# A change to a kernel

A Trainium2 kernel in raw Bass. Each change is traced through the code before it is run; then its result is given, and at the end why.

## The inputs

From the reference program:

~~~python
kernel_name = 'mk_decoder_postln_d1_seqx_r2_7bffa7'
~~~

The reference program's inputs, by name, type and shape:

~~~text
x: float32 [8, 512, 512]
ctx_1024: float32 [8, 512, 512]
mask_1_bf0: bool [1]
L0_attn_Wq: float32 [512, 512]
L0_attn_bq: float32 [512]
L0_attn_Wk: float32 [512, 512]
L0_attn_bk: float32 [512]
L0_attn_Wv: float32 [512, 512]
L0_attn_bv: float32 [512]
L0_attn_W0: float32 [512, 512]
L0_attn_b0: float32 [512]
L0_xattn_Wq: float32 [512, 512]
L0_xattn_Wk: float32 [512, 512]
L0_xattn_Wv: float32 [512, 512]
L0_xattn_Wo: float32 [512, 512]
L0_ffn_Win: float32 [512, 64]
L0_ffn_bin_: float32 [64]
L0_ffn_W1: float32 [64, 16]
L0_ffn_b1: float32 [64, 16]
L0_ffn_W2: float32 [64, 16]
L0_ffn_b2: float32 [64]
L0_ffn_Wout: float32 [64, 512]
L0_ffn_bout: float32 [512]
~~~

## The kernel

This version passes the check below. Parts that the changes do not touch are left out, as marked.

~~~python
from contextlib import ExitStack
import concourse.bass as bass
import numpy as np
from concourse import mybir
from concourse.alu_op_type import AluOpType as ALU
F32 = mybir.dt.float32
F32R = mybir.dt.float32r
ACT = mybir.ActivationFunctionType
AX = mybir.AxisListType
B, S, D = 8, 512, 512
H = 16
HD = D // H
P = 128
KT = D // P
QT = S // P
NGRP = 4
NC = 4
STEPS = NGRP * KT
LEAD = 6
EPS = 1e-5
M, INNER = 64, 16
FT = M * INNER // P
# ... lines 23 to 26 left out
        before, each = self.counts[name]
        return k if self.b is None else self.b * each + (before + k)
    def later(self, name, k, back):
        before, _ = self.counts[name]
# ... lines 31 to 35 left out
def attention_layer(nc, rope, source, second, resid, weights, out_dram, sums_dram, consts):
    wq_d, wk_d, wv_d, wo_d, bq_d, bk_d, bv_d, bo_d, table_d = weights
# ... lines 38 to 45 left out
    lead = []
    for s in range(LEAD):
        lead += max_slots(s)[:2] + ([("mt", 0)] if s == 4 else []) + max_slots(s)[2:]
    turn = [] if rope else [("turn", t) for t in range(QT)]
    att = []
    for n in range(STEPS):
        s = n + LEAD
        ms = max_slots(s) if s < H else []
        att += ms[:2] + ([("mt", (n + 2) // 4)] if n in (2, 6, 10) else []) + ms[2:]
    X0 = ring_order(turn + lead)
    X1 = ring_order(att + turn + lead)
    X2 = ring_order(att)
    nsplit = 4 if rope else 8
    COUNTS = {
# ... lines 60 to 66 stand in the diff
    with ctx:
        def sb(name, shape, dt=F32):
            return ctx.enter_context(nc.sbuf_tensor(("self_" if rope else "cross_") + name, shape, dt))
        def sem(name):
            return ctx.enter_context(nc.semaphore(("self_" if rope else "cross_") + name))
        Wh = [sb(f"w{n}_hi", [P, KT, D], F32R) for n in "qkv"]
        Wl = [sb(f"w{n}_lo", [P, KT, D], F32R) for n in "qkv"]
        Wo = sb("wo", [P, NGRP, D])
        qstk = sb("q_stack", [P, H, S], F32R)
        kstk = sb("k_stack", [P, H, S], F32R)
        xh = sb("x_hi", [P, KT, S], F32R)
        xl = sb("x_lo", [P, KT, S], F32R)
        O = sb("o", [P, NGRP, S])
        V = sb("v", [P, QT, D])
# ... lines 81 to 86 stand in the diff
        ssum = sb("ssum", [P, S])
        rsum = sb("rsum", [P, 16])
        rbc = sb("rbc", [P, S])
        bo = sb("bo", [P, D])
        ident = sb("ident", [P, P])
        ones = sb("ones", [P, 32])
# ... lines 93 to 98 stand in the diff
        st = sb("bn_stats", [P, 6])
        mv = sb("bn_mv", [P, 2, 2])
        lns = sb("ln_small", [P, 2, 4])
        G = [ctx.enter_context(nc.psum_tensor(f"{'self' if rope else 'cross'}_g{i}", [P, 512], F32)) for i in range(4)]
        X = [ctx.enter_context(nc.psum_tensor(f"{'self' if rope else 'cross'}_x{i}", [P, 512], F32)) for i in range(2)]
        OP = ctx.enter_context(nc.psum_tensor(f"{'self' if rope else 'cross'}_o_acc", [P, 512], F32))
        SP_ = ctx.enter_context(nc.psum_tensor(f"{'self' if rope else 'cross'}_s_acc", [P, 512], F32))
        def x_tile(at, k):
            return X[(k + (0 if at.b is None else len(X0))) % 2]
        w_in = [sem(f"w_in{i}") for i in range(3)]
        small_in, wo_in = sem("small_in"), sem("wo_in")
        w_hi, w_lo = sem("w_hi"), sem("w_lo")
        const_ready, bo_sum, bo_ready, bvb_ready, bvo_copied = (
# ... lines 112 to 122 stand in the diff
        o_full, o_copied, s_full, s_copied = sem("o_full"), sem("o_copied"), sem("s_full"), sem("s_copied")
        spread_in, recip_done, recip_out, rbc_in, o_ready = (
            sem("spread_in"), sem("recip_done"), sem("recip_out"), sem("rbc_in"), sem("o_ready"))
        res_in = [sem("res_in0"), sem("res_in1")]
# ... lines 127 to 133 stand in the diff
            for i, w in enumerate((wq_d, wk_d, wv_d)):
                sp.dma_start(prob[:, i], w).then_inc(w_in[i], 16)
                if i == 0:
# ... lines 137 to 142 stand in the diff
                sp.dma_start(bo[:, :], bo_d).then_inc(small_in, 16)
            sp.dma_start(Wo[:, :, :], wo_d).then_inc(wo_in, 16)
            def load_stage(at, b, t):
                if rope:
                    sp.wait_ge(x_split, at("split", max(t - 1, 0)))
                elif t < 2:
                    sp.wait_ge(x_full, at("x", 0))
                else:
# ... lines 151 to 159 stand in the diff
                parts = ((part_hi, part_hi, part_lo), (part_hi, part_lo, part_hi))[which]
                for a in range(NGRP):
                    for r, part in enumerate(parts):
                        sp.dma_start(dst[32 * r:32 * r + 32, 4 * a:4 * a + 4, :].bitcast(F32),
                                     part[32 * a:32 * a + 32]).then_inc(stack_in[a], 16)
            def max_rows(at, a, k):
                sp.wait_ge(negmax_ready, at("negmax", k))
                for r in range(2):
                    sp.dma_start(qstk[96 + r:97 + r, 4 * a:4 * a + 4, :].bitcast(F32),
                                 negm_hl[:, r, :].bitcast(F32)).then_inc(max_rows_in, 16)
            def spread(at, g):
                sp.wait_ge(s_copied, at("group", g + 1))
                sp.dma_start(rsum[:, :], ssum[0:P:32, :]).then_inc(spread_in, 16)
# ... lines 173 to 175 left out
            def recip_load(at, g):
# ... lines 177 to 179 left out
                src = bass.AP(sums_dram.tensor, g * NC * S, [[S, NC], [0, 32], [1, S]])
                sp.dma_start(rbc[:, :], src).then_inc(rbc_in, 16)
            def load_res(at, b, t):
                if t >= 2:
                    sp.wait_ge(y_out[t % 2], at("tile_dma", 16))
                sp.dma_start(res[:, t % 2], resid[b, t]).then_inc(res_in[t % 2], 16)
            def store(at, b, t):
                sp.wait_ge(ln_out, at("tile", t + 1))
                sp.dma_start(out_dram[b, t], res[:, t % 2]).then_inc(y_out[t % 2], 16)
# ... lines 189 to 195 left out
                recip_store(at, 0)
                recip_load(at, 0)
                spread(at, 1)
                max_rows(at, 3, 3)
                recip_store(at, 1)
                recip_load(at, 1)
                if not last:
                    for t in range(2, 4):
                        load_stage(at, b + 1, t)
                spread(at, 2)
                recip_store(at, 2)
                recip_load(at, 2)
            def project(at, b, first):
# ... lines 209 to 238 stand in the diff
                    load_res(at, b - 1, 3)
                max_rows(at, 0, 1 if first else NGRP)
                if not first:
                    store(at, b - 1, 2)
                    store(at, b - 1, 3)
                for t in range(2):
                    if not first:
                        sp.wait_ge(y_out[t], at("tile_dma", 32))
                    load_res(at, b, t)
            at = At(COUNTS)
            for t in range(2, 4):
                load_stage(at, 0, t)
            sp.wait_ge(w_lo, 3)
# ... lines 252 to 261 left out
            for t in range(2):
                store(at, b, t)
            for t in range(2, 4):
                load_res(at, b, t)
            for t in range(2, 4):
                store(at, b, t)
            for t in range(2):
                sp.wait_ge(y_out[t], at("tile_dma", 32))
        @block.gpsimd
        def _(pool):
            pool.memset(ident[:, :], 0.0).then_inc(const_ready, 1)
            pool.memset(ones[:, :], 1.0).then_inc(const_ready, 1)
            pool.memset(half[:, :], -0.5).then_inc(const_ready, 1)
            pool.memset(minus[:, :], -1.0).then_inc(const_ready, 1)
            pool.memset(eps[:, :], EPS).then_inc(const_ready, 1)
            pool.wait_ge(const_ready, 5)
            pool.memset(kstk[96:128, :, :].bitcast(F32), 1.0).then_inc(const_ready, 1)
# ... lines 279 to 289 stand in the diff
                if rope:
                    pool.tensor_tensor(sl, sl, bo[:, :], ALU.add).then_inc(bias_added, 1)
                    pool.wait_ge(bias_added, at("tile", t + 1))
                pool.wait_ge(g_evac, at("g", order[("out", t)] + 1))
                pool.tensor_tensor(sl, sl, rout[:, :], ALU.add).then_inc(r_added, 1)
            def ln_scalars(at, t):
                s, m = lns[:, t % 2], mv[:, t % 2]
                k = 4 * t
                pool.wait_ge(ln_stats, at("tile", t + 1))
                if t >= 2:
                    pool.wait_ge(ln_out, at("tile", t - 1))
                pool.tensor_tensor(s[:, 0:1], m[:, 1:2], eps[:, :], ALU.add).then_inc(ln_small, 1)
                pool.tensor_tensor(s[:, 1:2], m[:, 0:1], minus[:, :], ALU.mult).then_inc(ln_small, 1)
# ... lines 303 to 305 left out
                pool.tensor_tensor(s[:, 3:4], s[:, 1:2], s[:, 2:3], ALU.mult).then_inc(ln_small, 1)
            def attention(at):
                for g in range(NGRP):
                    for c in range(NC):
                        for kt in (0, 1):
                            pool.wait_ge(g_evac, at("g", G1[("score", KT * g + kt, c)] + 1))
                        if c == 0 and g > 0:
                            pool.wait_ge(s_full, at("group", g))
                        pool.tensor_tensor(acc[:, c], prob[:, (KT * g) % 3, c], prob[:, (KT * g + 1) % 3, c],
                                           ALU.add).then_inc(acc_added, 1)
                    for c in range(NC):
                        pool.wait_ge(g_evac, at("g", G1[("score", KT * g + 2, c)] + 1))
                        pool.wait_ge(acc_added, at("acc", 8 * g + c + 1))
                        pool.tensor_tensor(acc[:, c], acc[:, c], prob[:, (KT * g + 2) % 3, c],
                                           ALU.add).then_inc(acc_added, 1)
# ... lines 321 to 327 stand in the diff
                    ln_scalars(at, 0)
# ... lines 329 to 335 stand in the diff
                    add_res(at, 3, order)
                    ln_scalars(at, 3)
            def acc_free(at):
                if rope:
                    pool.wait_ge(unit_split, at("unit", 2 * KT))
                else:
                    pool.wait_ge(x_split, at("split", KT))
            if rope:
                pool.wait_ge(small_in, 64)
                pool.wait_ge(bvo_copied, 1)
                pool.tensor_tensor(bo[:, :], bo[:, :], rout[:, :], ALU.add).then_inc(bo_ready, 1)
                pool.wait_ge(bo_ready, 1)
            at = At(COUNTS)
# ... lines 349 to 356 left out
            attention(at)
            for t in range(QT):
                add_res(at, t, G2)
                ln_scalars(at, t)
        @block.scalar
        def _(act):
            for i in range(3):
                act.wait_ge(w_in[i], 16)
                act.activation(Wh[i][:, :, :], prob[:, i], ACT.Identity).then_inc(w_hi, 1)
            def wait_g(at, k):
                act.wait_ge(g_full, at("g", k + 1))
            def unit(at, u, k):
                wait_g(at, k)
# ... lines 370 to 376 stand in the diff
                act.activation(V[:, t], G[k % 4][:, :], ACT.Copy).then_inc(g_evac, 1)
            def rout_copy(at, t, k):
                wait_g(at, k)
                if t:
                    act.wait_ge(r_added, at("tile", t))
                act.activation(rout[:, :], G[k % 4][:, :], ACT.Copy).then_inc(g_evac, 1)
            def normalised(at, t):
                act.wait_ge(ln_small, at("ln_small", 4 * t + 4))
                act.activation(res[:, t % 2], res[:, t % 2], ACT.Identity, bias=lns[:, t % 2, 3:4],
                               scale=lns[:, t % 2, 2:3]).then_inc(ln_out, 1)
            def copy_o(at, g):
                act.wait_ge(o_full, at("group", g + 1))
                act.activation(O[:, g], OP[:, :], ACT.Copy).then_inc(o_copied, 1)
# ... lines 390 to 392 left out
                    act.wait_ge(spread_in, at("group_dma", 16 * g))
                act.activation(ssum[:, :], SP_[:, :], ACT.Copy).then_inc(s_copied, 1)
            def attention(at):
                for a in range(NGRP):
                    act.wait_ge(stack_in[a], at("stack", 0))
                for n in range(STEPS):
                    for c in range(NC):
                        k = G1[("score", n, c)]
                        wait_g(at, k)
                        if n >= 3:
                            if c == 0:
                                act.wait_ge(p_used, at("p_used", n - 2))
                            g, kt = divmod(n - 3, KT)
# ... lines 406 to 414 stand in the diff
                    copy_o(at, 3)
                    act.wait_ge(p_used, at("p_used", STEPS))
                    act.wait_ge(acc_added, at("acc", 2 * H))
                unit(at, 0, order[("q", 0)])
                if not first:
                    copy_s(at, 3)
                for u in range(1, KT):
                    unit(at, u, order[("q", u)])
                if not first:
                    for t in range(2):
                        rout_copy(at, t, order[("out", t)])
                    normalised(at, 0)
                for u in range(KT):
                    unit(at, KT + u, order[("k", u)])
                    if not first and u == 1:
                        normalised(at, 1)
                for t in range(QT):
                    values(at, t, order[("v", t)])
                if not first:
                    rout_copy(at, 2, order[("out", 2)])
                    rout_copy(at, 3, order[("out", 3)])
# ... lines 436 to 439 left out
            if rope:
# ... lines 441 to 444 left out
            if rope:
# ... lines 446 to 451 left out
            attention(at)
            copy_o(at, 3)
            copy_s(at, 3)
            for t in range(QT):
                rout_copy(at, t, G2[("out", t)])
                normalised(at, t)
        @block.vector
        def _(dve):
            seq = [0]
            def link(ins):
                ins.then_inc(dve_seq, 1)
                seq[0] += 1
                dve.wait_ge(dve_seq, seq[0])
# ... lines 465 to 470 stand in the diff
                if i == 0 and rope:
                    dve.wait_ge(small_in, 64)
                    dve.wait_ge(const_ready, 7)
                    for a in range(NGRP):
                        dve.tensor_scalar(O[:, a, 0:P], ident[:, :], 0.0, bv[:, a:a + 1],
                                          ALU.mult, ALU.add).then_inc(bvb_ready, 1)
            def split_self(at, t):
                dve.wait_ge(stage_in[t % 2], at("stage", 16 * (t // 2 + 1)))
                link(dve.tensor_copy(xh[:, t], stage[:, t % 2]))
                dve.tensor_tensor(xl[:, t], stage[:, t % 2], xh[:, t], ALU.subtract).then_inc(x_split, 1)
            def split_turned(at, t, k):
                dve.wait_ge(x_full, at("x", k + 1))
                src = x_tile(at, k)[:, :].rearrange("p (k t) -> p k t", k=KT)
                hi, lo = xh[:, :, P * t:P * t + P], xl[:, :, P * t:P * t + P]
                link(dve.tensor_copy(hi, src))
                dve.tensor_tensor(lo, src, hi, ALU.subtract).then_inc(x_done, 1)
            def split_context(at, t):
                if t == 0:
# ... lines 489 to 507 stand in the diff
            def reduce(at, k, s, qt):
                a, c = divmod(s, NC)
                dve.wait_ge(x_full, at("x", k + 1))
                dve.reduce_max(mx[:, a % 2, 4 * c + qt:4 * c + qt + 1], x_tile(at, k)[:, :], AX.X).then_inc(x_done, 1)
            def negate(at, k, n):
                dve.wait_ge(x_full, at("x", k + 1))
                if at.later("max_rows", 32 * (n - 1), 0) or n > 1:
                    dve.wait_ge(max_rows_in, at("max_rows", 32 * (n - 1)))
                dve.tensor_scalar(negm[:, :], x_tile(at, k)[0:16, 0:P], -1.0, None, ALU.mult).then_inc(x_done, 1)
                dve.wait_ge(x_done, at("x", k + 1))
                link(dve.tensor_copy(negm_hl[:, 0], negm[:, :]))
                dve.tensor_tensor(negm_hl[:, 1], negm[:, :], negm_hl[:, 0], ALU.subtract).then_inc(negmax_ready, 1)
            def recip(at, g):
                dve.wait_ge(spread_in, at("group_dma", 16 * (g + 1)))
                dve.reciprocal(rsum[:, :], rsum[:, :]).then_inc(recip_done, 1)
            def scale_o(at, g):
                dve.wait_ge(rbc_in, at("group_dma", 16 * (g + 1)))
                dve.wait_ge(o_copied, at("group", g + 1))
                dve.tensor_tensor(O[:, g], O[:, g], rbc[:, :], ALU.mult).then_inc(o_ready, 1)
            def stats(at, t):
# ... lines 528 to 530 left out
                link(dve.bn_stats(st[:, :], res[:, t % 2]))
                dve.bn_aggr(mv[:, t % 2], st[:, :]).then_inc(ln_stats, 1)
            def attention(at, last):
                order = X2 if last else X1
                for n in range(STEPS):
                    s = n + LEAD
                    for qt in range(QT):
                        if s < H:
                            reduce(at, order[("max", s, qt)], s, qt)
                        if qt == 1:
                            if n in (2, 6, 10):
                                negate(at, order[("mt", (n + 2) // 4)], (n + 2) // 4)
                            if n in (7, 11, 15):
                                recip(at, n // 4 - 1)
                            if n in (9, 13):
                                scale_o(at, n // 4 - 2)
                    if n in (11, 12, 13, 14) and not last:
                        t = n - 11
                        if rope:
                            split_self(at, t)
                        else:
# ... lines 552 to 573 stand in the diff
                        if s == 4 and qt == 1:
                            negate(at, xorder[("mt", 0)], 1 if first else NGRP)
                    if not first and s in (2, 4):
                        stats(at, 2 if s == 2 else 3)
            at = At(COUNTS)
            for t in range(4):
                if rope:
                    split_self(at, t)
                else:
                    split_turned(at, t, X0[("turn", t)])
            project(at, True, G0, X0)
            with dve.Fori(0, B - 1) as b:
                restart()
                at = At(COUNTS, b)
# ... lines 588 to 591 left out
            attention(at, True)
            recip(at, 3)
            scale_o(at, 3)
            for t in range(QT):
                stats(at, t)
        @block.tensor
        def _(pe):
            def g_bank(at, k):
                if at.later("g", k - 3, 0):
                    pe.wait_ge(g_evac, at("g", k - 3))
                return G[k % 4]
            def x_bank(at, k):
                if at.later("x", k - 1, 0):
                    pe.wait_ge(x_done, at("x", k - 1))
# ... lines 606 to 612 stand in the diff
                        last = pe.matmul(bank[:, :], w[:, kt, ms], x[:, kt, :], start=n == 0, stop=n == 3 * KT - 1)
                        n += 1
                last.then_inc(g_full, 1)
                return last
            def project_v(at, t, k):
                bank = g_bank(at, k)
                ts = slice(P * t, P * t + P)
                n = 0
                for kt in range(KT):
                    for x, w in ((xh, Wh[2]), (xh, Wl[2]), (xl, Wh[2])):
                        last = pe.matmul(bank[:, :], x[:, kt, ts], w[:, kt, :], start=n == 0, stop=n == 3 * KT - 1)
                        n += 1
                last.then_inc(g_full, 1)
            def out_part(at, t, a, k):
                bank = g_bank(at, k) if a == 0 else G[k % 4]
                last = pe.matmul(bank[:, :], O[:, a, P * t:P * t + P], Wo[:, a, :], start=a == 0, stop=a == NGRP - 1)
                if a == NGRP - 1:
# ... lines 630 to 638 left out
            def turn(at, t, k):
                bank = x_bank(at, k)
                pe.wait_ge(stage_in[t % 2], at("stage", 16 * (t // 2 + 1)))
                for kt in range(KT):
                    last = pe.transpose(bank[:, P * kt:P * kt + P], stage[:, t % 2, P * kt:P * kt + P], ident[:, :])
                last.then_inc(x_full, 1)
            def weighted(at, n):
                a, kt = divmod(n, KT)
                pe.wait_ge(g_evac, at("g", G1[("score", n, NC - 1)] + 1))
                if kt == 0:
                    if a:
                        pe.wait_ge(o_copied, at("group", a))
                for c in range(NC):
                    h = NC * c + a
                    last = pe.matmul(OP[32 * c:32 * c + 32, :], V[:, kt, HD * h:HD * h + HD], prob[:, n % 3, c],
                                     start=kt == 0, stop=kt == KT - 1, tile_position=(0, 32 * c))
                if kt < KT - 1:
                    last.then_inc(p_used, 1)
                    return
                last.then_inc(o_full, 1)
                if a:
                    pe.wait_ge(s_copied, at("group", a))
                for c in range(NC):
                    last = pe.matmul(SP_[32 * c:32 * c + 32, :], ones[:, :], prob[:, n % 3, c],
                                     start=True, stop=False, tile_position=(0, 32 * c))
                last.then_inc(p_used, 1)
            def sum_rest(at, g):
                pe.wait_ge(acc_added, at("acc", 8 * g + 8))
                for c in range(NC):
                    last = pe.matmul(SP_[32 * c:32 * c + 32, :], ones[:, :], acc[:, c],
                                     start=False, stop=True, tile_position=(0, 32 * c))
                last.then_inc(s_full, 1)
            def attention(at, last):
                order, xorder = (G2, X2) if last else (G1, X1)
                for n in range(STEPS):
                    a, kt = divmod(n, KT)
                    if kt == 0:
                        pe.wait_ge(max_rows_in, at("max_rows", 32 * a))
                    s = n + LEAD
                    for c in range(NC):
                        k = order[("score", n, c)]
                        bank = g_bank(at, k)
                        pe.matmul(bank[:, :], kstk[0:98, NC * a + c, P * kt:P * kt + P], qstk[0:98, NC * a + c, :],
# ... lines 682 to 692 stand in the diff
                        turn(at, n - 11, xorder[("turn", n - 11)])
                weighted(at, STEPS - 1)
            def project(at, first, order, xorder):
                if first:
                    pe.wait_ge(w_lo, 1)
                if rope:
                    pe.wait_ge(x_split, at("split", KT))
                else:
                    pe.wait_ge(x_done, at("x", xorder[("turn", QT - 1)] + 1))
                for u in range(KT):
                    last = project_t(at, 0, u, order[("q", u)])
                    if u == 0 and not first:
                        sum_rest(at, 3)
                if not first:
                    pe.wait_ge(o_ready, at("group", NGRP))
                    for t in range(2):
                        for a in range(NGRP):
                            out_part(at, t, a, order[("out", t)])
                if first:
                    pe.wait_ge(w_lo, 3)
# ... lines 713 to 719 stand in the diff
                    if s % NC == 0:
                        pe.wait_ge(stack_in[s // NC], at("stack", 96))
                    for qt in range(QT):
                        max_score(at, s, qt, xorder[("max", s, qt)])
                        if s == 4 and qt == 1:
                            max_turn(at, 0, xorder[("mt", 0)], xorder[("max", NC - 1, QT - 1)])
                        if not first and s < 4 and qt % 2:
                            t, a = 2 + s // 2, 2 * (s % 2) + qt // 2
                            out_part(at, t, a, order[("out", t)])
            at = At(COUNTS)
            pe.wait_ge(const_ready, 7)
            if rope:
                pe.wait_ge(bvb_ready, NGRP)
                pe.wait_ge(wo_in, 16)
                for a in range(NGRP):
                    last = pe.matmul(SP_[:, :], O[:, a, 0:P], Wo[:, a, :], start=a == 0, stop=a == NGRP - 1)
# ... lines 736 to 748 left out
            pe.wait_ge(o_ready, at("group", NGRP))
            for t in range(QT):
                for a in range(NGRP):
                    out_part(at, t, a, G2[("out", t)])
def feed_forward(nc, z, weights, out_dram, consts):
# ... lines 754 to 758 left out
    COUNTS = {"g": (0, len(G1)), "t": (QT, QT), "batch": (1, 1), "after": (0, 1), "half": (2, 2),
              "stage": (32, 32), "tile": (0, QT), "after16": (0, 16), "ln_small": (0, 4 * QT),
              "contract": (0, FT)}
    ctx = ExitStack()
    with ctx:
        def sb(name, shape, dt=F32):
            return ctx.enter_context(nc.sbuf_tensor("ffn_" + name, shape, dt))
        def sem(name):
            return ctx.enter_context(nc.semaphore("ffn_" + name))
# ... lines 768 to 775 left out
        w1c, b1c, w2c = sb("w1", [P, FT]), sb("b1", [P, FT]), sb("w2", [P, FT])
# ... lines 777 to 780 left out
        stage = sb("stage", [P, 2, D])
        zh, zl = sb("z_hi", [P, KT, S], F32R), sb("z_lo", [P, KT, S], F32R)
        s32, s_h, s_l = sb("s", [P, S]), sb("s_hi", [P, S], F32R), sb("s_lo", [P, S], F32R)
        hid = sb("hidden", [P, 4, S])
        g32, g_h, g_l = sb("g", [P, S]), sb("g_hi", [P, S], F32R), sb("g_lo", [P, S], F32R)
        res, rout = sb("res", [P, QT, D]), sb("rout", [P, 2, D])
        st, mv, lns = sb("bn_stats", [P, 6]), sb("bn_mv", [P, QT, 2]), sb("ln_small", [P, QT, 4])
        G = [ctx.enter_context(nc.psum_tensor(f"fg{i}", [P, 512], F32)) for i in range(4)]
        T = [ctx.enter_context(nc.psum_tensor(f"ft{i}", [P, 512], F32)) for i in range(2)]
        SP_ = ctx.enter_context(nc.psum_tensor("f_s", [P, 512], F32))
        GP = ctx.enter_context(nc.psum_tensor("f_g", [P, 512], F32))
        small_in, big_in, stage_in = sem("small_in"), sem("big_in"), [sem("stage_in0"), sem("stage_in1")]
        const_ready, weights_ready = sem("const_ready"), sem("weights_ready")
        g_full, g_evac, t_full, t_done = sem("g_full"), sem("g_evac"), sem("t_full"), sem("t_done")
        s_full, s_split, c_split = sem("s_full"), sem("s_split"), sem("c_split")
        contracted = sem("contracted")
        res_in, y_out = [sem(f"res_in{t}") for t in range(QT)], [sem(f"y_out{t}") for t in range(QT)]
        bias_added, r_added, ln_stats, ln_small, ln_out = (
            sem("bias_added"), sem("r_added"), sem("ln_stats"), sem("ln_small"), sem("ln_out"))
        dve_seq = sem("dve_seq")
        block = ctx.enter_context(nc.Block())
        @block.sync
        def _(sp):
            for t in range(2):
                sp.dma_start(stage[:, t], z[0, t]).then_inc(stage_in[t], 16)
# ... lines 806 to 812 left out
            def load_stage(at, b, t):
                sp.wait_ge(t_full, at("t", max(t - 1, 0)))
                sp.dma_start(stage[:, t % 2], z[b, t]).then_inc(stage_in[t % 2], 16)
# ... lines 816 to 835 left out
        def _(pool):
# ... lines 837 to 846 left out
            def batch(at):
# ... lines 848 to 850 left out
                for t in range(QT):
                    pool.wait_ge(bias_added, at("tile", t + 1))
                    pool.wait_ge(g_evac, at("g", G1[("out", t)] + 1))
# ... lines 854 to 857 left out
            def ln_scalars(at, t):
# ... lines 859 to 862 left out
                pool.tensor_tensor(s[:, 1:2], m[:, 0:1], minus[:, :], ALU.mult).then_inc(ln_small, 1)
# ... lines 864 to 866 left out
                pool.tensor_tensor(s[:, 3:4], s[:, 1:2], s[:, 2:3], ALU.mult).then_inc(ln_small, 1)
# ... lines 868 to 871 left out
        def _(act):
            act.wait_ge(small_in, 80)
            def batch(at):
                for f in range(FT):
# ... lines 876 to 879 left out
                    act.activation(hid[:, f % 4], G[k % 4][:, :], ACT.Relu, bias=b1c[:, f:f + 1],
                                   scale=w1c[:, f:f + 1]).then_inc(g_evac, 1)
                for t in range(QT):
# ... lines 883 to 886 left out
                    act.activation(rout[:, t % 2], G[k % 4][:, :], ACT.Copy).then_inc(g_evac, 1)
                for t in range(QT):
                    act.wait_ge(ln_small, at("ln_small", 4 * t + 4))
                    act.activation(res[:, t], res[:, t], ACT.Identity, bias=lns[:, t, 3:4],
# ... lines 891 to 895 left out
        def _(dve):
            seq = [0]
            def link(ins):
                ins.then_inc(dve_seq, 1)
                seq[0] += 1
                dve.wait_ge(dve_seq, seq[0])
            def restart():
                dve.sem_clear(dve_seq)
# ... lines 904 to 908 left out
            for f in range(FT):
                dve.tensor_scalar(w2b[:, f], block_mask[:, f], w2c[:, f:f + 1], None, ALU.mult).then_inc(weights_ready, 1)
# ... lines 911 to 914 left out
            def split(at):
                for t in range(QT):
                    dve.wait_ge(t_full, at("t", t + 1))
                    src = T[t % 2][:, :].rearrange("p (k t) -> p k t", k=KT)
                    hi, lo = zh[:, :, P * t:P * t + P], zl[:, :, P * t:P * t + P]
                    link(dve.tensor_copy(hi, src))
                    dve.tensor_tensor(lo, src, hi, ALU.subtract).then_inc(t_done, 1)
            def units(at):
                dve.wait_ge(s_full, at("batch", 1))
                link(dve.tensor_scalar(s32[:, :], SP_[:, :], b_in[:, 0:1], None, ALU.add))
                link(dve.tensor_copy(s_h[:, :], s32[:, :]))
                dve.tensor_tensor(s_l[:, :], s32[:, :], s_h[:, :], ALU.subtract).then_inc(s_split, 1)
            def contraction(at):
                dve.wait_ge(contracted, at("contract", FT))
                link(dve.tensor_scalar(g32[:, :], GP[:, :], b_g[:, 0:1], None, ALU.add))
                link(dve.tensor_copy(g_h[:, :], g32[:, :]))
                dve.tensor_tensor(g_l[:, :], g32[:, :], g_h[:, :], ALU.subtract).then_inc(c_split, 1)
            def stats(at):
                for t in range(QT):
# ... lines 934 to 936 left out
                    link(dve.bn_stats(st[:, :], res[:, t]))
                    dve.bn_aggr(mv[:, t], st[:, :]).then_inc(ln_stats, 1)
            at = At(COUNTS)
            split(at)
            units(at)
            with dve.Fori(0, B - 1) as b:
# ... lines 943 to 945 left out
                split(at)
# ... lines 947 to 953 left out
        def _(pe):
            pe.wait_ge(const_ready, 7)
            def turn(at):
                for t in range(QT):
                    pe.wait_ge(stage_in[t % 2], at("stage", 16 * (t // 2 + 1)))
                    if t >= 2 or at.b is not None:
                        pe.wait_ge(t_done, at("t", t - 1))
                    for kt in range(KT):
                        last = pe.transpose(T[t % 2][:, P * kt:P * kt + P], stage[:, t % 2, P * kt:P * kt + P],
# ... lines 963 to 972 left out
            def contract(at, f):
                pe.wait_ge(g_evac, at("g", G1[("inner", f)] + 1))
# ... lines 975 to 977 left out
            def inner(at):
                pe.wait_ge(s_split, at("batch", 0))
                for f in range(FT):
                    k = G1[("inner", f)]
                    if k >= 4:
                        pe.wait_ge(g_evac, at("g", k - 3))
# ... lines 984 to 991 left out
            def out(at):
                pe.wait_ge(c_split, at("after", 1))
                for t in range(QT):
                    k = G1[("out", t)]
                    pe.wait_ge(g_evac, at("g", k - 3))
                    ts = slice(P * t, P * t + P)
# ... lines 998 to 1004 left out
            with pe.Fori(0, B - 1) as b:
# ... lines 1006 to 1010 left out
                pe.wait_ge(g_evac, at("g", len(G1)))
# ... lines 1012 to 1014 left out
def program(nc, t):
    scratch = {n: nc.dram_tensor(n, (B, QT, P, D), F32, kind="Internal").ap() for n in ("y_scratch", "z_scratch")}
    sums = nc.dram_tensor("sums_scratch", (NGRP, NC, S), F32, kind="Internal").ap()
# ... lines 1018 to 1028 left out
def rotary_table():
    f = np.float32
    inv = f(1.0) / np.power(f(10000.0), np.arange(0, D, 2, dtype=f) / f(D), dtype=f)
    ang = (inv[:, None] * np.arange(S, dtype=f)[None, :]).astype(f)
    cos, sin = np.repeat(np.cos(ang), 2, 0), np.repeat(np.sin(ang), 2, 0)
    sin[0::2] *= f(-1.0)
    return np.ascontiguousarray(np.stack([cos, sin], 1).reshape(KT, P, 2, S).astype(f))
def spread_and_blocks():
    unit = (np.arange(FT)[:, None] * P + np.arange(P)[None, :]) // INNER
    spread = (np.arange(P)[:, None, None] % M == unit[None]).astype(np.float32)
    blocks = (unit.T[:, :, None] == np.arange(M)[None, None]).astype(np.float32)
    return np.ascontiguousarray(spread), np.ascontiguousarray(blocks)
def kernel(**inputs):
# ... lines 1042 to 1046 left out
    def grouped(w):
        return np.ascontiguousarray(w.reshape(NC, NGRP, HD, -1).transpose(0, 2, 1, 3).reshape(P, NGRP, -1))
# ... lines 1049 to 1051 left out
    arrays = {
        "x": a["x"].reshape(B, QT, P, D),
        "xT": np.ascontiguousarray(a["x"].transpose(0, 2, 1)).reshape(B, KT, P, S),
        "ctxT": np.ascontiguousarray(a["ctx_1024"].transpose(0, 2, 1).reshape(B, KT, P, S).transpose(0, 2, 1, 3)),
# ... lines 1056 to 1073 left out
    return r.results[0]["out"].reshape(B, S, D)
~~~

## The check

Each version is built for the chip and then run in the instruction-level simulator with its race detector on. The run must end, and the outputs must be finite and agree with the reference within bounds. A version can fail by a data race, a semaphore race, a deadlock, NaN or inf, wrong values, a read of memory that it has not written, or a refusal by the build. The simulator fills memory that was never written with NaN and refuses most reads of bytes that still belong to an earlier tile.

## Change 1, to the kernel above

~~~diff
--- before.py
+++ after.py
@@ -60,7 +60,7 @@
         "g": (len(G0), len(G1)), "x": (len(X0), len(X1)), "p_used": (0, STEPS), "acc": (0, 2 * H),
         "group": (0, NGRP), "group_dma": (0, 16 * NGRP), "negmax": (1, NGRP), "max_rows": (32, 32 * NGRP),
         "stack": (96, 96), "split": (KT, KT), "unit": (2 * KT, 2 * KT),
-        "stage": (32, 32), "table": (64, 64), "ctx": (16, 16), "tile": (0, QT), "tile_dma": (0, 32),
+        "stage": (32, 32), "table0": (48, 48), "table1": (16, 16), "ctx": (16, 16), "tile": (0, QT), "tile_dma": (0, 32),
         "ln_small": (0, 4 * QT),
     }
     ctx = ExitStack()
@@ -81,6 +81,7 @@
         prob = sb("prob", [P, 3, NC, S])
         part_hi, part_lo, work = prob[:, 0], prob[:, 1], prob[:, 2]
         acc = sb("acc", [P, NC, S])
+        table0 = sb("table0", [P, 2, S]) if rope else None
         stage = sb("stage", [P, 2, S])
         res = sb("res", [P, 2, D])
         rout = sb("rout", [P, D])
@@ -93,6 +94,7 @@
         half, minus, eps = sb("neg_half", [P, 1]), sb("minus_one", [P, 1]), sb("eps", [P, 1])
         bqk = sb("bqk", [P, 2, KT])
         bv = sb("bv", [P, NGRP])
+        pause = sb("pause", [P, 2])
         mx = sb("mx", [P, 2, 16])
         negm = sb("negm", [16, P])
         negm_hl = sb("negm_hl", [16, 2, P], F32R)
@@ -112,11 +114,12 @@
             sem("const_ready"), sem("bo_sum"), sem("bo_ready"), sem("bvb_ready"), sem("bvo_copied"))
         stage_in = [sem("stage_in0"), sem("stage_in1")]
         table_in = [sem("table_in0"), sem("table_in1")]
+        table0_in = sem("table0_in")
         ctx_in = sem("ctx_in")
         x_split = sem("x_split")
         g_full, g_evac = sem("g_full"), sem("g_evac")
         x_full, x_done = sem("x_full"), sem("x_done")
-        swapped, sin_done, unit_split = sem("swapped"), sem("sin_done"), sem("unit_split")
+        swapped, cos_done, sin_done, unit_split = sem("swapped"), sem("cos_done"), sem("sin_done"), sem("unit_split")
         stack_in = [sem(f"stack_in{a}") for a in range(NGRP)]
         negmax_ready, max_rows_in = sem("negmax_ready"), sem("max_rows_in")
         p_used, acc_added = sem("p_used"), sem("acc_added")
@@ -127,7 +130,23 @@
         y_out = [sem("y_out0"), sem("y_out1")]
         bias_added, r_added, ln_stats, ln_small, ln_out = (
             sem("bias_added"), sem("r_added"), sem("ln_stats"), sem("ln_small"), sem("ln_out"))
-        dve_seq = sem("dve_seq")
+        pause_set, dve_seq = sem("pause_set"), sem("dve_seq")
+        def row_tile(u):
+            return u if u < KT else (KT - u % KT) % KT
+        def table_slot(u):
+            return {1: 0, 3: 0, 2: 1}[row_tile(u)]
+        def table(u):
+            if row_tile(u) == 0:
+                return table0
+            slot = table_slot(u)
+            return acc[:, 2 * slot:2 * slot + 2]
+        def wait_table(eng, at, u):
+            if row_tile(u) == 0:
+                eng.wait_ge(table0_in, 16)
+            else:
+                n = {1: 1, 3: 2, 5: 2, 7: 3, 2: 1, 6: 1}[u]
+                name = ("table0", "table1")[table_slot(u)]
+                eng.wait_ge(table_in[table_slot(u)], at(name, 16 * n))
         block = ctx.enter_context(nc.Block())
         @block.sync
         def _(sp):
@@ -137,6 +156,7 @@
                     for t in range(2):
                         sp.dma_start(stage[:, t], source[0, t]).then_inc(stage_in[t], 16)
             if rope:
+                sp.dma_start(table0[:, :, :], table_d[0]).then_inc(table0_in, 16)
                 sp.dma_start(bqk[:, 0], bq_d).then_inc(small_in, 16)
                 sp.dma_start(bqk[:, 1], bk_d).then_inc(small_in, 16)
                 sp.dma_start(bv[:, :], bv_d).then_inc(small_in, 16)
@@ -151,9 +171,10 @@
                     sp.wait_ge(x_full, at("x", (X0 if at.b is None else X1)[("turn", t - 2)] + 1))
                 sp.dma_start(stage[:, t % 2], source[b, t]).then_inc(stage_in[t % 2], 16)
             def load_table(at, u):
-                if u >= 2:
-                    sp.wait_ge(unit_split, at("unit", u - 1))
-                sp.dma_start(acc[:, 2 * (u % 2):2 * (u % 2) + 2], table_d[u % KT]).then_inc(table_in[u % 2], 16)
+                if u >= 3:
+                    sp.wait_ge(unit_split, at("unit", 2 if u == 3 else 6))
+                slot = table_slot(u)
+                sp.dma_start(acc[:, 2 * slot:2 * slot + 2], table_d[row_tile(u)]).then_inc(table_in[slot], 16)
             def stacks(at, which):
                 sp.wait_ge(unit_split, at("unit", KT * (which + 1)))
                 dst = (qstk, kstk)[which]
@@ -209,30 +230,22 @@
                 if not first:
                     sp.wait_ge(s_full, at("group", NGRP))
                 if rope:
-                    load_table(at, 0)
                     load_table(at, 1)
+                    load_table(at, 2)
                 else:
                     sp.dma_start(acc[:, :, :], second[b]).then_inc(ctx_in, 16)
                 if not first:
                     spread(at, 3)
-                if rope:
-                    load_table(at, 2)
-                if not first:
                     recip_store(at, 3)
                     recip_load(at, 3)
                 if rope:
                     load_table(at, 3)
                 stacks(at, 0)
-                if rope:
-                    load_table(at, 4)
-                    load_table(at, 5)
-                    load_table(at, 6)
                 if not first:
                     store(at, b - 1, 0)
+                    store(at, b - 1, 1)
                 if rope:
                     load_table(at, 7)
-                if not first:
-                    store(at, b - 1, 1)
                 stacks(at, 1)
                 if not first:
                     load_res(at, b - 1, 2)
@@ -279,11 +292,16 @@
             pool.wait_ge(const_ready, 6)
             pool.affine_select(out=ident[:, :], in_=ident[:, :], compare_op=ALU.not_equal, fill=1.0,
                                base=0, pattern=[[-1, P]], channel_multiplier=1).then_inc(const_ready, 1)
-            def unit_sin(at, u):
+            def unit_products(at, u, k):
+                if u == KT:
+                    for a in range(NGRP):
+                        pool.wait_ge(stack_in[a], at("stack", 48))
+                wait_table(pool, at, u)
+                pool.wait_ge(g_evac, at("g", k + 1))
+                w, w2 = work[:, 2 * (u % 2)], work[:, 2 * (u % 2) + 1]
+                pool.tensor_tensor(part_lo[:, row_tile(u)], w, table(u)[:, 0], ALU.mult).then_inc(cos_done, 1)
                 pool.wait_ge(swapped, at("unit", u + 1))
-                pool.wait_ge(table_in[u % 2], at("table", 16 * (u // 2 + 1)))
-                w = work[:, 2 * (u % 2) + 1]
-                pool.tensor_tensor(w, w, acc[:, 2 * (u % 2) + 1], ALU.mult).then_inc(sin_done, 1)
+                pool.tensor_tensor(w2, w2, table(u)[:, 1], ALU.mult).then_inc(sin_done, 1)
             def add_res(at, t, order):
                 sl = res[:, t % 2]
                 pool.wait_ge(res_in[t % 2], at("tile_dma", 16 * (t // 2 + 1)))
@@ -321,7 +339,7 @@
             def project(at, first, order):
                 if rope:
                     for u in range(KT):
-                        unit_sin(at, u)
+                        unit_products(at, u, order[("q", u)])
                 if not first:
                     for t in range(2):
                         add_res(at, t, order)
@@ -329,7 +347,7 @@
                     ln_scalars(at, 1)
                 if rope:
                     for u in range(KT, 2 * KT):
-                        unit_sin(at, u)
+                        unit_products(at, u, order[("k", u - KT)])
                 if not first:
                     add_res(at, 2, order)
                     ln_scalars(at, 2)
@@ -370,7 +388,7 @@
                 if u >= 2:
                     act.wait_ge(unit_split, at("unit", u - 1))
                 dst = work[:, 2 * (u % 2)]
-                bias = bqk[:, u // KT, u % KT:u % KT + 1] if rope else 0.0
+                bias = bqk[:, u // KT, row_tile(u):row_tile(u) + 1] if rope else 0.0
                 act.activation(dst, G[k % 4][:, :], ACT.Identity, bias=bias).then_inc(g_evac, 1)
             def values(at, t, k):
                 wait_g(at, k)
@@ -406,9 +424,9 @@
                             if kt < 3:
                                 act.wait_ge(acc_added, at("acc", 8 * g + (4 if kt == 2 else 0) + c + 1))
                         act.activation(prob[:, n % 3, c], G[k % 4][:, :], ACT.Exp, scale=SCALE).then_inc(g_evac, 1)
-                        if c == 0 and n % KT == 1 and n > 4:
+                        if c == 3 and n % KT == 0 and n > 0:
                             copy_o(at, n // KT - 1)
-                        if c == 0 and n % KT == 2 and n > 4:
+                        if c == 1 and n % KT == 2 and n > 4:
                             copy_s(at, n // KT - 1)
             def project(at, first, order):
                 if not first:
@@ -465,6 +483,9 @@
             def restart():
                 dve.sem_clear(dve_seq)
                 seq[0] = 0
+            if rope:
+                dve.memset(pause[:, :], 0.0).then_inc(pause_set, 1)
+                dve.wait_ge(pause_set, 1)
             for i in range(3):
                 dve.wait_ge(w_hi, i + 1)
                 dve.tensor_tensor(Wl[i][:, :, :], prob[:, i], Wh[i][:, :, :], ALU.subtract).then_inc(w_lo, 1)
@@ -489,19 +510,24 @@
                     dve.wait_ge(ctx_in, at("ctx", 16))
                 link(dve.tensor_copy(xh[:, t], acc[:, t]))
                 dve.tensor_tensor(xl[:, t], acc[:, t], xh[:, t], ALU.subtract).then_inc(x_split, 1)
-            def unit(at, u, k):
-                mt = u % KT
+            def swap(at, u, k):
+                if rope:
+                    dve.wait_ge(g_evac, at("g", k + 1))
+                    w, w2 = work[:, 2 * (u % 2)], work[:, 2 * (u % 2) + 1]
+                    link(dve.tensor_copy(pause[:, 1:2], pause[:, 0:1]))
+                    dve.stream_shuffle(w2, w, [i ^ 1 for i in range(32)]).then_inc(swapped, 1)
+            def split(at, u, k):
+                mt = row_tile(u)
                 w, w2 = work[:, 2 * (u % 2)], work[:, 2 * (u % 2) + 1]
-                if u == KT:
-                    for a in range(NGRP):
-                        dve.wait_ge(stack_in[a], at("stack", 48))
-                dve.wait_ge(g_evac, at("g", k + 1))
                 if rope:
-                    dve.wait_ge(table_in[u % 2], at("table", 16 * (u // 2 + 1)))
-                    dve.tensor_tensor(part_lo[:, mt], w, acc[:, 2 * (u % 2)], ALU.mult)
-                    dve.stream_shuffle(w2, w, [i ^ 1 for i in range(32)]).then_inc(swapped, 1)
+                    dve.wait_ge(cos_done, at("unit", u + 1))
                     dve.wait_ge(sin_done, at("unit", u + 1))
                     link(dve.tensor_tensor(w, part_lo[:, mt], w2, ALU.add))
+                else:
+                    if u == KT:
+                        for a in range(NGRP):
+                            dve.wait_ge(stack_in[a], at("stack", 48))
+                    dve.wait_ge(g_evac, at("g", k + 1))
                 link(dve.tensor_copy(part_hi[:, mt].bitcast(F32R), w))
                 dve.tensor_tensor(part_lo[:, mt].bitcast(F32R), w, part_hi[:, mt].bitcast(F32R),
                                   ALU.subtract).then_inc(unit_split, 1)
@@ -552,22 +578,29 @@
                             split_turned(at, t, order[("turn", t)])
                 scale_o(at, 2)
             def project(at, first, order, xorder):
-                unit(at, 0, order[("q", 0)])
+                swap(at, 0, order[("q", 0)])
+                swap(at, 1, order[("q", 1)])
                 if not first:
                     recip(at, 3)
-                unit(at, 1, order[("q", 1)])
-                unit(at, 2, order[("q", 2)])
+                split(at, 0, order[("q", 0)])
+                swap(at, 2, order[("q", 2)])
+                split(at, 1, order[("q", 1)])
                 if not first:
                     scale_o(at, 3)
-                unit(at, 3, order[("q", 3)])
+                swap(at, 3, order[("q", 3)])
+                split(at, 2, order[("q", 2)])
+                split(at, 3, order[("q", 3)])
                 if not rope:
                     for t in range(KT):
                         split_context(at, t)
                 if not first:
                     stats(at, 0)
                     stats(at, 1)
-                for u in range(KT):
-                    unit(at, KT + u, order[("k", u)])
+                swap(at, KT, order[("k", 0)])
+                for u in range(1, KT):
+                    swap(at, KT + u, order[("k", u)])
+                    split(at, KT + u - 1, order[("k", u - 1)])
+                split(at, 2 * KT - 1, order[("k", KT - 1)])
                 for s in range(LEAD):
                     for qt in range(QT):
                         reduce(at, xorder[("max", s, qt)], s, qt)
@@ -606,7 +639,7 @@
                 return x_tile(at, k)
             def project_t(at, i, u, k):
                 bank = g_bank(at, k)
-                ms = slice(P * u, P * u + P)
+                ms = slice(P * row_tile(u), P * row_tile(u) + P)
                 n = 0
                 for kt in range(KT):
                     for w, x in ((Wh[i], xh), (Wh[i], xl), (Wl[i], xh)):
@@ -682,11 +715,11 @@
                                   start=True, stop=True).then_inc(g_full, 1)
                         if s < H:
                             max_score(at, s, c, xorder[("max", s, c)])
+                        if c == 1 and n > 0:
+                            weighted(at, n - 1)
                         if c == 1 and n in (2, 6, 10):
                             max_turn(at, (n + 2) // 4, xorder[("mt", (n + 2) // 4)],
                                      xorder[("max", n + LEAD - 1, QT - 1)])
-                    if n > 0:
-                        weighted(at, n - 1)
                     if n > 4 and n % KT == 1:
                         sum_rest(at, n // KT - 1)
                     if n in (11, 12, 13, 14) and not last and not rope:
@@ -713,7 +746,7 @@
                 if not rope:
                     pe.wait_ge(x_split, at("split", KT))
                 for u in range(KT):
-                    project_t(at, 1, u, order[("k", u)])
+                    project_t(at, 1, KT + u, order[("k", u)])
                 for t in range(QT):
                     project_v(at, t, order[("v", t)])
                 for s in range(LEAD):
~~~

### Trace

1. Hunks in order.
- COUNTS: "table" becomes "table0" (48,48) and "table1" (16,16).
- New SBUF `table0` [P,2,S] (rope only) and `pause` [P,2]. New semaphores `table0_in`, `cos_done`, `pause_set`. New helpers `row_tile`, `table_slot`, `table`, `wait_table`.
- sync: one-off DMA of `table0`. `load_table` now runs for u = 1, 2, 3, 7. Store of tile 1 moves ahead of `load_table(at, 7)`.
- gpsimd: `unit_products` does the cos and sin products, and takes the `stack_in` 48 wait.
- scalar: bias row by `row_tile`. `copy_o` moves to c == 3 of n = 4, 8, 12, `copy_s` to c == 1.
- vector: `unit` splits into `swap` and `split`, interleaved; `recip(3)` moves earlier; a `pause` memset and copy are added.
- tensor: `project_t` weight columns by `row_tile`. `weighted(n-1)` moves to after c == 1. The k projection passes KT+u.

2. Space. Bytes per partition: Wh and Wl 49152, Wo 8192, q/k stacks 65536, xh/xl 16384, O and V 16384, prob 24576, acc 8192, giving 188416. Then table0 4096, stage 4096, res 4096, rout 2048, ssum 2048, rsum 64, rbc 2048, bo 2048: 208960. Then ident 512, ones 128, three scalars 12, bqk 32, bv 16, pause 8, mx 128, negm 512, negm_hl 1024, st 24, mv 16, lns 32: 211404. The Trainium skill's SBUF page leaves about 208 KiB after the descriptor scratch. Rounding the small ones to 32 bytes adds about 150. It fits with roughly 1.2 KiB left. Three more semaphores stay below the 256 on the core, of which some are reserved.

3. Do rows, tables and biases agree? `row_tile` for u = 0..7 gives 0,1,2,3,0,3,2,1. `project_t` slices columns by it, ACT takes `bqk[:, u // KT, row_tile(u)]`, and `split` writes `part_hi[:, mt]` with the same mt. Each k row is written once at its own place, so the stack DMAs see the old layout. Cross attention uses the same map with bias 0.0. Values agree.

4. Table counts. Slot 0 receives rows 1, 3, 1 for u = 1, 3, 7: three loads, 48. Slot 1 receives row 2 once: 16. Waits: u=1→16, u=3→32, u=5→32 (row 3 still resident), u=7→48; u=2 and u=6→16. Second batch, b = 0 in the loop: u=7 waits 48+48 = 96, the sixth slot 0 load. `table0_in` is raised once and waited at 16, with no clear printed.

5. Can a load overwrite a table in use? Load 3 waits unit_split 2, meaning split(1) finished, and that one waited `cos_done` and `sin_done` at 2. Load 7 waits 6, so split(5) and Pool's reads of row 3 are done. Across batches, loads 1 and 2 follow `s_full` at group 4, after `sum_rest(3)` read acc. In the other direction `acc_free` waits unit_split 8 before accumulation. Loads on one slot never overlap in flight, so no count is mixed.

6. Work slots. Unit 0: ACT writes w and raises g_evac; DVE shuffles w into w2 and raises `swapped`; Pool multiplies w into part_lo (`cos_done`), waits `swapped`, and multiplies w2 in place (`sin_done`). Both engines only read w meanwhile. split(0) waits both before `link(dve.tensor_tensor(w, part_lo[:, mt], w2, ALU.add))`. Unit 2 reuses slot 0: ACT waits unit_split 1, and swap(2) waits unit 2's g_evac, coming after split(0) on DVE. Last, swap(7) waits unit 7's evacuation, which needs unit_split 6, and split(5) precedes swap(7). Every reuse is ordered.

7. Does Pool's write to part_lo land on live data? For the first batch part_lo = prob[:,1] is weight data read by ACT and DVE. Pool waits g_evac, which follows ACT's Wh reads, PE's g_full, and PE's wait on DVE's x_split 4. Those splits come behind the Wl operations; the Trainium skill's PSUM page calls the ScalarE and VectorE queues strict FIFO, so the later completion covers the reads. In later batches ACT waited p_used STEPS and acc_added 2H before unit 0. For k, the wait removed from DVE in rope is on Pool: `pool.wait_ge(stack_in[a], at("stack", 48))` for all four a. DVE's part_hi write at split(4) follows `cos_done` 5, which inherits it. Cross keeps its own wait inside `split`.

8. Could the projection lock up? DVE runs swap0, swap1, recip3, split0, swap2, split1, scale_o3, swap3, split2, split3. swap1 needs ACT unit 1, behind `copy_s(3)`, which needs sum_rest(3) from PE after q0; neither needs a split. recip3 needs spread(3), issued on sync after loads 1 and 2. recip_store and recip_load then run before load 3's wait on unit_split 2, so scale_o3 is fed. Pool's product 3 needs load 3, which needs only split(1), earlier than scale_o3. In cross, recip3 stands ahead of split(0), but needs only units 0 and s_copied.

9. Middle and k part. stats(0), stats(1) need Pool's add_res after products 0..3, with out_part after q3 on PE. Store of tile 1 waits ln_out 2: `normalised(1)` follows ACT unit 5, which needs unit_split 4. Load 7 is not needed before that, so moving the store ahead closes no cycle. DVE then: swap4, swap5, split4, swap6, split5, swap7, split6, split7. ACT unit 6 waits unit_split 5 = split4, issued before swap6.

10. Attention, step 4. PE issues scores c 0,1, then weighted(3) after g_evac of score (3,3), raising o_full; then scores c 2,3. ACT does exp (4,3), then `copy_o(0)` with o_full met. PE step 5 runs weighted(4), which waits o_copied 1 before starting OP again: no bank conflict. sum_rest(0) ends step 5; ACT's copy_s(0) comes at n=6, c=1. weighted(7) at step 8 waits s_copied 1. Later, copy_o(1), copy_o(2) at n = 8, 12 and copy_s(1), copy_s(2) at 10, 14 match the waits at steps 9, 13 and 12, 16 (tail). ACT's p_used n-2 at step n needs weighted(n-3), issued at PE step n-2.

11. Does weighted before max_turn disturb rings? It uses only OP and SP_, while max_turn remains between c=1 and c=2, so X order stands. At n=6, weighted(5) needs exp (5,3), whose waits are p_used 3 and acc_added up to 8, available from scores 0..2. SP_'s open group is still closed by sum_rest before its next start. copy_o writes O[:,0] at n=4 after the previous out_part, since o_full follows it on PE.

12. Pause and operands. `pause` is zeroed on DVE, waited through `pause_set`, and each copy is linked; column 0 is written before its first read. Only the rope layer uses it. Pool operands are all SBUF F32. const_ready remains 7. Where the split reads an F32 part_lo and rewrites it as F32R, the add is linked first.

13. One unseen place: Pool's project calls (lines 349 to 356) are left out. `order[("q", u)]` is now read in the first projection too; the parameter is required and unlabelled there, so nothing printed contradicts a proper dictionary.

14. Weighing: no fault was found. The riskiest new access is Pool's write to part_lo at u = KT while q stack DMAs read it, closed by the `stack_in` wait at 48 inside `unit_products`. Second is the slot 0 reuse, closed by unit_split 2 and 6. The small space margin and the unseen calls leave some doubt. The forecast is a pass.

Verdict before the run: it passes the check (chance of passing: 86 in 100).

### Result

The version passed the check.

## Why change 1 passed

A near version failed with a data race:

~~~text
RaceCondition: Single-core race (core 0)
WRITE(self_pause) without proper synchronization with prior op WRITE(self_pause) which is DVE instruction #17, but this WRITE is only synchronized with DVE instructions through #16.
Prior Instruction I-1813 : DVE TensorCopy wait:S[self_g_evac]>=1 out=[dt.float32@self_pause_set+1:[[2, 128], [1, 1]]] in=[dt.float32@self_pause_set:[[2, 128], [1, 1]]] 
Current Instruction I-1816 : DVE TensorCopy wait:S[self_g_evac]>=2 out=[dt.float32@self_pause_set+1:[[2, 128], [1, 1]]] in=[dt.float32@self_pause_set:[[2, 128], [1, 1]]] 
~~~

From that version to this one:

~~~diff
--- before.py
+++ after.py
@@ -515,5 +515,5 @@
                     dve.wait_ge(g_evac, at("g", k + 1))
                     w, w2 = work[:, 2 * (u % 2)], work[:, 2 * (u % 2) + 1]
-                    dve.tensor_copy(pause[:, 1:2], pause[:, 0:1])
+                    link(dve.tensor_copy(pause[:, 1:2], pause[:, 0:1]))
                     dve.stream_shuffle(w2, w, [i ^ 1 for i in range(32)]).then_inc(swapped, 1)
             def split(at, u, k):
~~~

The easiest place to break is the scratch copy added in `swap`. In the rope layer `project` begins with `swap(at, 0, ...)` and `swap(at, 1, ...)`. Between them stands no `split` and so no other link. Both write the same bytes, `pause[:, 1:2]`.

The near version had the bare `dve.tensor_copy(pause[:, 1:2], pause[:, 0:1])`. Its message names this pair: I-1813, waiting for `self_g_evac` >= 1, and I-1816, waiting for >= 2. The second write was synchronized with DVE only through #16, and the first is #17. The wait on `g_evac` orders the copy after ScalarE's evacuation, not after the earlier VectorE copy.

The passing version wraps the copy in `link`, so `dve.wait_ge(dve_seq, seq[0])` waits for its completion before the shuffle and before the next copy. The rule, that two VectorE writes to the same bytes need synchronization between them, here a completion wait, comes from the message.

`swap(at, KT, ...)` and the following swap also stand back to back and likely need the same link; the message does not name them.

On a chip the unlinked pair looks harmless: both copies carry the 0.0 set by `dve.memset(pause[:, :], 0.0)`, and no printed line reads column 1. That was not run.

The other risks close too. `cos_done` and `sin_done` precede the add, `stack_in` at 48 precedes Pool's first k product, and unit_split 2 and 6 guard the table slot.

The trace in hindsight. Step 12 decided the point that the near run exposes: "each copy is linked". It did not ask what an unlinked copy would meet, and step 14 ranked Pool's write to `part_lo` as the riskiest access instead. Steps 4 to 10 closed the table, work-slot and attention orders by their lines. The recount gives 211404 bytes, table waits of 16, 32, 32 and 48 for u = 1, 3, 5 and 7, and 96 for u = 7 in the second batch, as written. Step 13 rested on left-out Pool calls. The pass settles that doubt and the space margin of step 2 for the build and simulator.

To carry over. When a change adds a scratch write that repeats to the same bytes on VectorE, ScalarE or GpSimd, check that a completion wait or an explicit drain lies between each two writes. Look above all where reordering has put two of the calls back to back, since a wait on another engine's semaphore that does not follow the first write's completion, as `g_evac` here, does not order them.
